# A change to a kernel

A Trainium2 kernel in raw Bass. Each change is traced through the code before it is run; then its result is given, and at the end why.

## The inputs

From the reference program:

~~~python
kernel_name = 'mk_conv_preact_d1_conv_nchw2048_r4_e35d4c'
_drawn_inputs = setup_inputs
def setup_inputs(seed: int=0):
    np.random.seed(seed)
    _w = jnp.asarray
    def _rec_inputs():
        import jax
        import jax.numpy as jnp
        _gk = jax.random.key(seed)
        x = -0.0004039 + 1 * jax.random.normal(jax.random.fold_in(_gk, 1), (4, 512, 32, 48), jnp.float32)
        return x
    x = _rec_inputs()
    def _L0_conv_setup():
        import jax, jax.numpy as jnp
        import numpy as np
        key = jax.random.key(seed)
        k1, k2, k3 = jax.random.split(key, 3)
        N, C, H, W = (4, 512, 32, 48)
        feature = jax.random.normal(k1, (N, C, H, W), dtype=jnp.float32)
        conv_w = jax.random.normal(k2, (C, C, 1, 9), dtype=jnp.float32) * 0.01
        conv_b = jax.random.normal(k3, (C,), dtype=jnp.float32) * 0.01
        prelu_a = jnp.asarray(0.25, dtype=jnp.float32)
        return {'feature': feature, 'conv_w': conv_w, 'conv_b': conv_b, 'prelu_a': prelu_a}
    _L0_conv_all = _L0_conv_setup()
    _L0_conv_in = {k: v for k, v in _L0_conv_all.items() if k in ('conv_w', 'conv_b', 'prelu_a')}
    del _L0_conv_all
    return {'x': x, 'L0_conv_conv_w': _L0_conv_in['conv_w'], 'L0_conv_conv_b': _L0_conv_in['conv_b'], 'L0_conv_prelu_a': _L0_conv_in['prelu_a']}
def setup_inputs(seed=0):
    import zlib
    import numpy as np
    out = dict(_drawn_inputs(seed))
    spreads = {}
    factors = {'L0_conv_conv_b': 8.0}
    for name, (base, spread) in spreads.items():
        noise = np.random.default_rng([zlib.crc32(name.encode()), seed]).standard_normal(out[name].shape)
        drawn = base * np.exp(spread * noise) if base else spread * noise
        out[name] = jnp.asarray(drawn.astype(out[name].dtype))
    for name, factor in factors.items():
        out[name] = (out[name] * factor).astype(out[name].dtype)
    return out
~~~

## The kernel

This version passes the check below.

~~~python
from contextlib import ExitStack
import concourse.bass as bass
from concourse import mybir
ALU = mybir.AluOpType
ACT = mybir.ActivationFunctionType
F32 = mybir.dt.float32
P = 128
GROUP = 16
EPS = 1e-5
PIECES = [[16, 16, 16], [16, 16, 16], [16, 16, 16], [16, 16, 8, 4, 4]]
UNITS = [(0, 0), (0, 1), (0, 2), (0, 3), (1, 0), (1, 1), (1, 2), (2, 0), (3, 0),
         (2, 1), (3, 1), (2, 2), (3, 2), (1, 3), (2, 3), (3, 3)]
EARLY = 4
LATER = 11
AHEAD = 8
PER_STEP = 4
WARM_UP = 24
ORDER = [("part", 0), ("whole", 0), ("part", 1), ("part", 2), ("whole", 1), ("whole", 2), ("part", 3), ("whole", 3)]
def scan_program(nc, x, w, bias_in, slope_in, out):
    _, N, W, KT, H = x.shape
    COLS = N * H
    FEAT = KT * COLS
    C = KT * P
    FWD = W - 1
    STEPS = 2 * FWD
    FULL = 512
    BY_ACT = KT - 1
    assert KT == 4 and N == 4 and FEAT == FULL
    with ExitStack() as ctx:
        def sb(name, shape):
            return ctx.enter_context(nc.sbuf_tensor(name, shape, F32))
        def sem(name):
            return ctx.enter_context(nc.semaphore(name))
        xio = sb("xio", [P, N, W, KT, H])
        state = sb("state", [P, W, KT, COLS])
        w_t = sb("w_t", [P, KT, C])
        above = sb("above", [P, 2, KT, COLS])
        below = sb("below", [P, 2, KT, COLS])
        same_group = sb("same_group", [P, P])
        bias = sb("bias", [P, KT])
        slope = sb("slope", [P, 1])
        neg_bias = sb("neg_bias", [P, KT])
        neg_slope = sb("neg_slope", [P, 1])
        minus_half = sb("minus_half", [P, KT])
        bstat = sb("bstat", [P, N, KT, 10, 3])
        chan = sb("chan", [P, N, KT, 2])
        dev = sb("dev", [P, KT])
        dev2 = sb("dev2", [P, KT])
        var_eps = sb("var_eps", [P, KT])
        mean = sb("mean", [P, N, KT])
        rstd = sb("rstd", [P, N, KT])
        psum = ctx.enter_context(nc.psum_tensor("psum", [P, 8, FULL], F32))
        gmean = psum[:, 6, 256:256 + N * KT].rearrange("p (n k) -> p n k", n=N)
        gvar = psum[:, 7, 256:256 + KT]
        x_loaded = [[sem(f"x_loaded{n}_{i}") for i in range(len(PIECES[n]))] for n in range(N)]
        w_loaded = [sem(f"w_loaded{k}") for k in range(KT)]
        small_loaded = sem("small_loaded")
        counts_set = sem("counts_set")
        group_made = sem("group_made")
        act_step = sem("act_step")
        act_stats = sem("act_stats")
        stats_done = sem("stats_done")
        chan_done = sem("chan_done")
        gmean_done = sem("gmean_done")
        dev_done = sem("dev_done")
        dev2_done = sem("dev2_done")
        gvar_done = sem("gvar_done")
        var_done = sem("var_done")
        mean_kept = sem("mean_kept")
        rstd_done = sem("rstd_done")
        first_done = sem("first_done")
        norm_done = sem("norm_done")
        tile_done = sem("tile_done")
        above_done = sem("above_done")
        below_done = sem("below_done")
        part_done = sem("part_done")
        negated = sem("negated")
        state_ready = sem("state_ready")
        with_input = sem("with_input")
        out_ready = sem("out_ready")
        stored = sem("stored")
        SROW, XROW = W * FEAT, N * W * KT * H
        def reg(eng, value, low, high):
            return value if isinstance(value, int) else eng.snap(value, min_val=low, max_val=high)
        def ready(eng, ap):
            eng.lower_ap(ap)
            return ap
        def state_tile(eng, step, o):
            return bass.AP(state, reg(eng, step * FEAT + o * COLS, 0, SROW - COLS), [[SROW, P], [1, COLS]])
        def state_step(eng, step):
            return bass.AP(state, reg(eng, step * FEAT, 0, SROW - FEAT), [[SROW, P], [H, N], [COLS, KT], [1, H]])
        def xio_step(eng, step):
            return bass.AP(xio, reg(eng, step * (KT * H), 0, XROW - (N - 1) * W * KT * H - KT * H),
                           [[XROW, P], [W * KT * H, N], [H, KT], [1, H]])
        def source(j, forward):
            return j if forward else j * -1 + STEPS
        def target(j, forward):
            return j + 1 if forward else j * -1 + (STEPS - 1)
        def loop(eng, first, last, body):
            n = (last - first) // 2
            if n > 1:
                with eng.Fori(0, n) as turn:
                    for u in range(2):
                        body(turn * 2 + (first + u), (first + u) % 2)
                first += 2 * n
            for j in range(first, last):
                body(j, j % 2)
        def starts(n):
            return [sum(PIECES[n][:i]) for i in range(len(PIECES[n]))]
        def x_piece(n, i, k):
            w0 = starts(n)[i]
            return xio[:, n, w0:w0 + PIECES[n][i], k, :]
        def by_act(n, i, k):
            return k == BY_ACT and PIECES[n][i] == 16
        def records(n, k, i):
            return sum(1 if by_act(n, q, k) else 2 for q in range(i))
        block = ctx.enter_context(nc.Block())
        @block.sync
        def _(sp):
            for n in range(N):
                for i, w0 in enumerate(starts(n)):
                    steps = slice(w0, w0 + PIECES[n][i])
                    sp.dma_start(xio[:, n, steps, :, :], x[:, n, steps, :, :]).then_inc(x_loaded[n][i], 16)
            for k in range(KT):
                sp.dma_start(w_t[:, k, :], w[k * P:(k + 1) * P, :]).then_inc(w_loaded[k], 16)
            for i in range(W):
                step = W - 1 - i
                sp.wait_ge(out_ready, i + 1)
                sp.dma_start(out[:, :, step, :, :], xio[:, :, step, :, :]).then_inc(stored, 16)
            sp.wait_ge(stored, 16 * W)
        @block.tensor
        def _(pe):
            pe.wait_ge(group_made, 1)
            for n in range(N):
                if n == N - 1:
                    pe.wait_ge(x_loaded[n][1], 16)
                    for _ in range(WARM_UP):
                        nc.tensor.matmul(psum[:, 5, 0:P], same_group[:, :], same_group[:, :], start=True, stop=True)
                pe.wait_ge(chan_done, n + 1)
                nc.tensor.matmul(gmean[:, n, :], same_group[:, :], chan[:, n, :, 0],
                                 start=True, stop=True).then_inc(gmean_done, 1)
                if n > 0:
                    pe.wait_ge(var_done, n)
                nc.tensor.matmul(gvar, same_group[:, :], chan[:, n, :, 1], start=True, stop=False)
                pe.wait_ge(dev2_done, n + 1)
                nc.tensor.matmul(gvar, same_group[:, :], dev2[:, :], start=False, stop=True).then_inc(gvar_done, 1)
            def slot(forward):
                def body(j, par):
                    xs = [ready(pe, state_tile(pe, source(j, forward), k)) for k in range(KT)]
                    before = [reg(pe, j * 4 + (k - 3), 1, 4 * STEPS) for k in range(KT)]
                    seen = set()
                    for k, o in UNITS:
                        if k not in seen:
                            seen.add(k)
                            if isinstance(j, int) and j == 0:
                                pe.wait_ge(w_loaded[k], 16)
                            else:
                                pe.wait_ge(state_ready, before[k])
                        mm = nc.tensor.matmul(psum[:, 4 * par + o, 0:COLS], w_t[:, k, o * P:(o + 1) * P],
                                              xs[k], start=k == 0, stop=k == 3)
                        if k == 3:
                            mm.then_inc(tile_done, 1)
                return body
            pe.wait_ge(first_done, 1)
            slot(True)(0, 0)
            loop(pe, 1, FWD, slot(True))
            loop(pe, FWD, STEPS, slot(False))
        @block.scalar
        def _(act):
            act.dma_start(bias[:, :], bias_in[:, :]).then_inc(small_loaded, 16)
            act.dma_start(slope[:, :], slope_in.partition_broadcast(P)).then_inc(small_loaded, 16)
            act.wait_ge(counts_set, 1)
            junk = state[:, W - 1, :, :].rearrange("p k c -> p (k c)").rearrange("p (w h) -> p w h", h=H)
            done = 0
            for n in range(N):
                for i in range(len(PIECES[n])):
                    if not by_act(n, i, BY_ACT):
                        continue
                    record = bstat[:, n, BY_ACT, records(n, BY_ACT, i), :]
                    act.wait_ge(x_loaded[n][i], 16)
                    nc.scalar.activation(junk, x_piece(n, i, BY_ACT), ACT.Identity, scale=1.0 / FULL,
                                         accum_out=record[:, 1:2]).then_inc(act_step, 1)
                    done += 1
                    act.wait_ge(act_step, done)
                    nc.scalar.activation(junk, x_piece(n, i, BY_ACT), ACT.Square, scale=-1.0, bias=record[:, 1:2],
                                         accum_out=record[:, 2:3]).then_inc(act_stats, 1)
                    act.wait_ge(act_stats, done)
            act.wait_ge(small_loaded, 32)
            nc.scalar.mul(neg_bias[:, :], bias[:, :], -1.0).then_inc(negated, 1)
            nc.scalar.mul(neg_slope[:, :], slope[:, :], -1.0).then_inc(negated, 1)
            act.wait_ge(negated, 2)
            def body(j, par):
                nth = [reg(act, j * 4 + (o + 1), 1, 4 * STEPS) for o in range(KT)]
                for o in range(KT):
                    act.wait_ge(tile_done, nth[o])
                    z = psum[:, 4 * par + o, 0:COLS]
                    nc.scalar.activation(above[:, par, o, :], z, ACT.Relu, bias=bias[:, o:o + 1],
                                         scale=1.0).then_inc(above_done, 1)
                    nc.scalar.activation(below[:, par, o, :], z, ACT.Relu, bias=neg_bias[:, o:o + 1],
                                         scale=-1.0).then_inc(below_done, 1)
            loop(act, 0, STEPS, body)
        @block.vector
        def _(dve):
            steps = [0]
            kept = [0]
            def block_stats(n, i):
                dve.wait_ge(x_loaded[n][i], 16)
                for k in range(KT):
                    if not by_act(n, i, k):
                        at = records(n, k, i)
                        last = nc.vector.bn_stats(
                            bstat[:, n, k, at:at + 2, :].rearrange("p r v -> p (r v)"), x_piece(n, i, k))
                return last
            def channel_stats(n, last):
                last.then_inc(stats_done, 1)
                dve.wait_ge(stats_done, n + 1)
                dve.wait_ge(act_stats, sum(by_act(m, i, BY_ACT) for m in range(n + 1) for i in range(len(PIECES[m]))))
                for k in range(KT):
                    used = records(n, k, len(PIECES[n]))
                    last = nc.vector.bn_aggr(chan[:, n, k, :],
                                             bstat[:, n, k, 0:used, :].rearrange("p r v -> p (r v)"))
                last.then_inc(chan_done, 1)
            def deviations(n):
                dve.wait_ge(chan_done, n + 1)
                dve.wait_ge(gmean_done, n + 1)
                nc.vector.tensor_tensor(dev[:, :], chan[:, n, :, 0], gmean[:, n, :],
                                        ALU.subtract).then_inc(dev_done, 1)
                dve.wait_ge(dev_done, n + 1)
                nc.vector.tensor_tensor(dev2[:, :], dev[:, :], dev[:, :], ALU.mult).then_inc(dev2_done, 1)
                nc.vector.tensor_copy(mean[:, n, :], gmean[:, n, :]).then_inc(mean_kept, 1)
            def variance(n):
                dve.wait_ge(gvar_done, n + 1)
                if n > 0:
                    dve.wait_ge(rstd_done, n)
                nc.vector.tensor_scalar(var_eps[:, :], gvar, EPS, None, ALU.add).then_inc(var_done, 1)
            def normalise(n, k, w0, w1):
                return nc.vector.tensor_scalar(
                    state[:, w0:w1, k, n * H:(n + 1) * H], xio[:, n, w0:w1, k, :],
                    mean[:, n, k:k + 1], rstd[:, n, k:k + 1], ALU.subtract, ALU.mult)
            nc.vector.memset(bstat[:, :, BY_ACT, :, :], float(FULL)).then_inc(counts_set, 1)
            nc.vector.memset(minus_half[:, :], -0.5).then_inc(counts_set, 1)
            after = []
            for n in range(N):
                for i in range(len(PIECES[n])):
                    last = block_stats(n, i)
                    if n > 0 and i == 0:
                        deviations(n - 1)
                    if n > 0 and i == 1:
                        variance(n - 1)
                    if n > 0 and i == 2:
                        dve.wait_ge(rstd_done, n)
                        dve.wait_ge(mean_kept, n)
                        for k in range(KT):
                            normalise(n - 1, k, 0, EARLY)
                channel_stats(n, last)
            deviations(N - 1)
            variance(N - 1)
            dve.wait_ge(mean_kept, N)
            dve.wait_ge(rstd_done, N)
            for k in range(KT):
                last = normalise(N - 1, k, 0, 1)
            last.then_inc(first_done, 1)
            for k in range(KT):
                last = normalise(N - 1, k, 1, EARLY)
            last.then_inc(norm_done, 1)
            def slot(forward):
                def body(j, par):
                    sts = [ready(dve, state_tile(dve, target(j, forward), o)) for o in range(KT)]
                    nth = [reg(dve, j * 4 + (o + 1), 1, 4 * STEPS) for o in range(KT)]
                    def part(o):
                        dve.wait_ge(above_done, nth[o])
                        nc.vector.tensor_tensor(sts[o], above[:, par, o, :], sts[o], ALU.add).then_inc(part_done, 1)
                    def whole(o):
                        dve.wait_ge(part_done, nth[o])
                        dve.wait_ge(below_done, nth[o])
                        nc.vector.scalar_tensor_tensor(sts[o], below[:, par, o, :], neg_slope[:, 0:1], sts[o],
                                                       ALU.mult, ALU.add).then_inc(state_ready, 1)
                    for what, o in ORDER:
                        (part if what == "part" else whole)(o)
                return body
            def add_input(j, step):
                place = ready(dve, xio_step(dve, step))
                result = ready(dve, state_step(dve, step))
                dve.wait_ge(state_ready, reg(dve, j * 4 + 4, 1, 4 * STEPS))
                return nc.vector.tensor_tensor(place, place, result, ALU.add)
            later = [(n, k, w0, w0 + LATER) for w0 in range(EARLY, W, LATER) for n in range(N) for k in range(KT)]
            assert (W - EARLY) % LATER == 0
            beside = -(-(len(later) - AHEAD) // PER_STEP)
            def normalise_more(first, last):
                for q, (n, k, w0, w1) in enumerate(later[first:last]):
                    ins = normalise(n, k, w0, w1)
                    if (first + q + 1) % (N * KT) == 0:
                        ins.then_inc(norm_done, 1)
            normalise_more(0, AHEAD)
            dve.wait_ge(norm_done, 1)
            dve.wait_ge(negated, 2)
            for j in range(beside):
                if j + 1 >= EARLY and (j + 1 - EARLY) % LATER == 0:
                    part = 1 + (j + 1 - EARLY) // LATER
                    assert AHEAD + j * PER_STEP >= part * N * KT, "normalised too late"
                    dve.wait_ge(norm_done, 1 + part)
                slot(True)(j, j % 2)
                normalise_more(AHEAD + j * PER_STEP, AHEAD + (j + 1) * PER_STEP)
            dve.wait_ge(norm_done, 1 + len(later) // (N * KT))
            loop(dve, beside, FWD, slot(True))
            add_input(FWD - 1, W - 1).then_inc(out_ready, 1)
            def slot_out(j, par):
                slot(False)(j, par)
                add_input(j, target(j, False)).then_inc(out_ready, 1)
            loop(dve, FWD, STEPS, slot_out)
        @block.gpsimd
        def _(pool):
            groups = same_group[:, :].rearrange("p (a b) -> p a b", b=GROUP)
            nc.gpsimd.memset(same_group[:, :], 1.0 / GROUP).then_inc(with_input, 1)
            pool.wait_ge(with_input, 1)
            nc.gpsimd.affine_select(out=groups, in_=groups, compare_op=ALU.is_ge, fill=0.0, base=0,
                                    pattern=[[-GROUP, P // GROUP], [0, GROUP]],
                                    channel_multiplier=1).then_inc(with_input, 1)
            pool.wait_ge(with_input, 2)
            nc.gpsimd.affine_select(out=groups, in_=groups, compare_op=ALU.is_ge, fill=0.0, base=GROUP - 1,
                                    pattern=[[GROUP, P // GROUP], [0, GROUP]],
                                    channel_multiplier=-1).then_inc(group_made, 1)
            pool.wait_ge(counts_set, 2)
            for n in range(N):
                pool.wait_ge(var_done, n + 1)
                nc.gpsimd.tensor_tensor(rstd[:, n, :], var_eps[:, :], minus_half[:, :],
                                        ALU.pow).then_inc(rstd_done, 1)
def kernel(**inputs):
    import numpy as np
    import concourse.bacc as bacc
    from concourse.bass_utils import run_bass_kernel_spmd
    x = np.asarray(inputs["x"])
    N, C, H, W = x.shape
    KT = C // P
    taps = np.asarray(inputs["L0_conv_conv_w"])
    arrays = {
        "in_x": x.reshape(N, KT, P, H, W).transpose(2, 0, 4, 1, 3),
        "in_w": taps[:, :, 0, taps.shape[3] // 2].T,
        "in_bias": np.asarray(inputs["L0_conv_conv_b"]).reshape(KT, P).T,
        "in_slope": np.atleast_1d(np.asarray(inputs["L0_conv_prelu_a"])),
    }
    arrays = {name: np.ascontiguousarray(a) for name, a in arrays.items()}
    nc = bacc.Bacc("TRN2", target_bir_lowering=False, num_devices=1, dynamic_dma_scratch_size=1024)
    aps = [nc.dram_tensor(name, a.shape, mybir.dt.from_np(a.dtype), kind="ExternalInput").ap()
           for name, a in arrays.items()]
    out = nc.dram_tensor("out_y", arrays["in_x"].shape, F32, kind="ExternalOutput").ap()
    scan_program(nc, *aps, out)
    r = run_bass_kernel_spmd(nc, [arrays], core_ids=[0])
    y = r.results[0]["out_y"]
    return np.ascontiguousarray(y.transpose(1, 3, 0, 4, 2).reshape(N, C, H, W))
~~~

## The check

Each version is built for the chip and then run in the instruction-level simulator with its race detector on. The run must end, and the outputs must be finite and agree with the reference within bounds. A version can fail by a data race, a semaphore race, a deadlock, NaN or inf, wrong values, a read of memory that it has not written, or a refusal by the build. The simulator fills memory that was never written with NaN and refuses most reads of bytes that still belong to an earlier tile.

## Change 1, to the kernel above

~~~diff
--- before.py
+++ after.py
@@ -34,8 +34,6 @@
         xio = sb("xio", [P, N, W, KT, H])
         state = sb("state", [P, W, KT, COLS])
         w_t = sb("w_t", [P, KT, C])
-        above = sb("above", [P, 2, KT, COLS])
-        below = sb("below", [P, 2, KT, COLS])
         same_group = sb("same_group", [P, P])
         bias = sb("bias", [P, KT])
         slope = sb("slope", [P, 1])
@@ -50,8 +48,10 @@
         mean = sb("mean", [P, N, KT])
         rstd = sb("rstd", [P, N, KT])
         psum = ctx.enter_context(nc.psum_tensor("psum", [P, 8, FULL], F32))
-        gmean = psum[:, 6, 256:256 + N * KT].rearrange("p (n k) -> p n k", n=N)
-        gvar = psum[:, 7, 256:256 + KT]
+        above = psum[:, :, COLS:2 * COLS].rearrange("p (u o) c -> p u o c", u=2)
+        below = psum[:, :, 2 * COLS:3 * COLS].rearrange("p (u o) c -> p u o c", u=2)
+        gmean = psum[:, 6, 3 * COLS:3 * COLS + N * KT].rearrange("p (n k) -> p n k", n=N)
+        gvar = psum[:, 7, 3 * COLS:3 * COLS + KT]
         x_loaded = [[sem(f"x_loaded{n}_{i}") for i in range(len(PIECES[n]))] for n in range(N)]
         w_loaded = [sem(f"w_loaded{k}") for k in range(KT)]
         small_loaded = sem("small_loaded")
~~~

### Trace

1. The diff, hunk by hunk.
   - Hunk 1 deletes the SBUF tensors `above` and `below`, each [P, 2, KT, COLS] fp32.
   - Hunk 2 rebinds both names to views of `psum`, at columns `COLS:2 * COLS` and `2 * COLS:3 * COLS` of all eight banks. `gmean` and `gvar` move from column 256 to column 3*COLS in banks 6 and 7. No semaphore, wait or instruction changes.

2. Shapes. The input is (4, 512, 32, 48), so N=4, H=32, W=48, KT=4, COLS=128, FWD=47 and STEPS=94. A bank holds 512 fp32. The matmul output `psum[:, 4 * par + o, 0:COLS]` uses columns 0–127, `above` 128–255, `below` 256–383, `gmean` 384–399 in bank 6, and `gvar` 384–387 in bank 7. The split `"p (u o) c -> p u o c", u=2` makes `above[:, par, o, :]` lie in bank 4*par+o. Columns are disjoint, all in range, and `z`, `above` and `below` of one (par, o) share one bank.

3. Operand legality. ScalarE reads PSUM and writes fp32 to PSUM, which is allowed. `tensor_tensor(sts[o], above..., sts[o])` and `scalar_tensor_tensor(sts[o], below..., neg_slope..., sts[o])` have one PSUM tensor input each, the other being `state` in SBUF. The one-PSUM-input limit of VectorE is kept, and GpSimd touches neither view. The build has no reason here to refuse, and SBUF use shrinks.

4. Does `start=k == 0` damage `above` or `below` in the same bank? The Trainium skill's PSUM page says that `first_mm` clears written-bits over the bank, not data. Only columns 0–127 are accumulated, so values in 128–383 survive, and no matmul group depends on their bits.

5. Can PE overwrite or collide with a bank of step j when it returns at j+2? For j=2, k=0, PE waits `before[0]` = 2*4-3 = 5 on `state_ready`. Value 5 means that step 0's four `whole` operations and the first of step 1 have finished. Each `whole(o)` waits `below_done` of its o and `part_done`, so all reads of banks 0–3 for step 0 are over. A middle trip, j=50, waits 197 = 4*49+1, covering step 48; the last, j=93, waits 369 = 4*92+1, covering step 91. The same chain orders ScalarE's rewriting of `above` and `below` through `tile_done`. PE is safe.

6. Statistics views. `gmean` for image n is read by `deviations(n)` before VectorE reaches the later `chan_done` increment that releases the next `gmean` matmul; `gvar` reuse waits `var_done`. Warm-up writes bank 5, columns 0–127. Main-loop writes to banks 6 and 7 start only after `first_done`, behind `rstd_done`. The column move is harmless.

7. ScalarE against VectorE inside one step. At j=0, o=0, par=0, ScalarE waits `tile_done` ≥ 1, then runs `activation(above[:, par, o, :], z, ...)`, which increments `above_done` to 1. It goes straight on to `activation(below[:, par, o, :], z, ...)`, which reads bank 0 columns 0–127 and writes bank 0 columns 256–383. No wait stands between them. VectorE's `part(0)` waits only `dve.wait_ge(above_done, nth[o])` with nth=1, then reads bank 0 columns 128–255.

8. Does any line order `part(0)` against the `below` activation? `whole(0)` waits `below_done`, but it comes after `part(0)` in `ORDER`. ScalarE waits nothing from VectorE. So the read of `above` and the read and write by the `below` activation are unordered, both in bank 0 and on all 128 partitions. The skill's PSUM page says that two different engines on one bank and quadrant at once collide even at disjoint columns, reads against reads included, and that the hardware does not arbitrate. With `above` in SBUF this overlap touched no common bank.

9. Other trips. At j=47 (par 1), o=2, `part(2)` waits `above_done` ≥ 191 while the `below` activation of the same tile uses bank 6; the same gap. At j=93, o=3, bank 7 is exposed equally. `whole(o)` is clean: `below_done` for o closes ScalarE's last access to that bank, and ScalarE has moved to the next one.

10. Weighing. Values, bits, operands and waits against PE hold. The remaining fault is the unordered same-bank pair in step 7, first met at step 0 with bank 0 and repeated for every tile, since the signal releasing VectorE also frees ScalarE to start on that bank. No byte overlaps, so the only doubt is whether the detector treats the bank as the unit. The forecast is a data race in the form of a PSUM bank conflict.

Verdict before the run: it fails with a data race (chance of passing: 10 in 100).

### Result

The version failed with a data race.

~~~text
PsumBankConflict: PSUM bank conflict (core 0): DVE READ(psum) and the earlier Activation WRITE(psum) both use PSUM bank 0, partitions 0-31, and nothing orders them: the earlier instruction is Activation instruction #28 and engine DVE is only synchronized with Activation instructions through #27.
Prior Instruction I-578 : ACT Activation out=[dt.float32@psum_set+256:[[4096, 128], [1, 128]]] in=[dt.float32@psum_set:[[4096, 128], [1, 128]], dt.float32@neg_bias_set:[[4, 128], [1, 1]], -1, 0] func=ActivationFunctionType.Relu  update:S[below_done]++1
Current Instruction I-781 : DVE TensorTensor wait:S[above_done]>=1 out=[dt.float32@state_set+512:[[24576, 128], [1, 128]]] in=[dt.float32@psum_set+128:[[4096, 128], [1, 128]], dt.float32@state_set+512:[[24576, 128], [1, 128]]] op=AluOpType.add  update:S[part_done]++1
~~~

## Trying a fix

Steps 7 and 8 found this fault: DVE's TensorTensor I-781, released by above_done at 1, meets Activation #28, I-578, in bank 0, while DVE is synchronized only through #27. The part(o) read must also wait for below_done at nth[o], ScalarE's last use of that bank.

~~~diff
--- before.py
+++ after.py
@@ -270,4 +270,5 @@
                     def part(o):
                         dve.wait_ge(above_done, nth[o])
+                        dve.wait_ge(below_done, nth[o])
                         nc.vector.tensor_tensor(sts[o], above[:, par, o, :], sts[o], ALU.add).then_inc(part_done, 1)
                     def whole(o):
~~~

Both ScalarE uses of bank 4*par+o now end before VectorE reads above there, for all 94 steps. ScalarE waits for nothing from VectorE, so no wait cycle arises, and below_done reaches nth[o] once per tile. ScalarE returns to a bank two steps later, behind PE's state_ready wait. The remaining risk is a hidden conflict in the statistics or between PE and a reader, but those orders reach the same banks as before or are covered by that wait. Chance of passing: 93 in 100.

The patched version passed the check.

The run confirms that waiting for `below_done` in `part(o)` clears the conflict; the patched version was not run on a chip. It cures the fault and keeps both buffers in PSUM, but gives up the overlap of `part(o)` with the `below` activation. "must also wait" is too strong: `above` could return to SBUF. "ScalarE waits for nothing from VectorE" is false: it waits for `counts_set`, and for VectorE indirectly through `tile_done`.

## Why change 1 failed

The deciding rule is on the Trainium skill's PSUM page: accesses by two engines to one bank and quadrant must be ordered, even at disjoint columns.

The same waits stand in the passing kernel. There `above` and `below` lay in SBUF, so VectorE touched no PSUM in the scan.

The results on a chip could be wrong: the page reports `PSUM_COLLISION` and mostly wrong data for colliding readers when such accesses overlap, while a write that collided only with a read landed intact.

The trace in hindsight. Steps 7 and 8 decided it, and the run of the patched version bears them out.

Step 4 is false as worded: "Only columns 0–127 are accumulated". The `gvar` group also accumulates, with `start=False`, at columns 384–387 of bank 7; it ends before `first_done`, so the step's conclusion stands.

Step 8's "ScalarE waits nothing from VectorE" is also false as worded: ScalarE waits `counts_set`, which a VectorE memset raises, and `tile_done` follows VectorE's `first_done` and earlier `state_ready`. None of these waits holds the `below` activation back until `part(o)` of the same tile has ended, so the gap remains.

Step 10 is false where it says that "the signal releasing VectorE also frees ScalarE to start on that bank": ScalarE never waits for `above_done`, and it reaches the `below` activation by its own program order.

Recounted and right: waits 5, 197 and 369 in step 5, and 191 with bank 6 in step 9.

The result settles the doubt in step 10: the detector takes the bank and partitions as its unit, not the bytes.

To carry over. When a buffer passed between two engines moves from SBUF into PSUM, check each semaphore against every access that another engine still makes to that bank and quadrant, not only against the bytes handed over.
